# A change to a kernel

A Trainium2 kernel in raw Bass. Each change is traced through the code before it is run; then its result is given, and at the end why.

## The inputs

From the reference program:

~~~python
kernel_name = 'mk_adj_resnorm_d4_adj_r2_5a3117'
~~~

The reference program's inputs, by name, type and shape:

~~~text
x: float32 [8192, 64]
adj: int32 [8192, 8192]
L0_gnn_W: float32 [2, 64, 64]
L0_gnn_lin_w: float32 [2, 128, 32]
L0_gnn_lin_b: float32 [2, 32]
L0_gnn_attn: float32 [2, 32, 1]
L0_gnn_mlp_w: float32 [192, 64]
L0_gnn_mlp_b: float32 [64]
L1_gnn_weight: float32 [128, 64]
L1_gnn_bias: float32 [64]
L2_gnn_weight_w: float32 [64, 64]
L2_gnn_weight_a: float32 [128, 1]
L2_gnn_bias: float32 [64]
L3_gnn_W: float32 [64, 64]
L3_gnn_a: float32 [128, 1]
~~~

## The kernel

This version passes the check below. Parts that the changes do not touch are left out, as marked.

~~~python
from contextlib import ExitStack
import numpy as np
import concourse.bass as bass
from concourse import mybir
F32 = mybir.dt.float32
BF16 = mybir.dt.bfloat16
I32 = mybir.dt.int32
ALU = mybir.AluOpType
ACT = mybir.ActivationFunctionType
AX = mybir.AxisListType.X
P = 128
N = 8192
# ... lines 13 to 18 stand in the diff
NGR = NU
NQ = 4
QC = N // NQ
SLOTS = 16
CH = 5
CAP = CH * P
GW = 1024
GB = N // GW
BIG = 1.0e30
TB = 4
NB = NT // TB
NEG = 9.0e15
# ... lines 31 to 37 stand in the diff
MLP2 = NL * RC
WT = MLP2 + C
A2 = WT + 4 * (C + 1)
LT = A2 + 4
AV = LT + 2 * 2 * C
LB = AV + 2
BLOB = LB + 2 * (C + 1)
WT_OF = {0: 0, 1: 1, 3: 2, 4: 3}
class Count:
    def __init__(self, sem):
        self.sem, self.base, self.turn, self.per, self.k = sem, 0, 0, 0, 0
    def start(self, base, turn, per):
        assert self.k == self.per, (self.k, self.per)
        self.base, self.turn, self.per, self.k = base, turn, per, 0
    def at(self):
        return self.turn * self.per + (self.base + self.k)
def build(nc, x_in, adj_in, blob_in, out):
    adj_t = adj_in.rearrange("(t p) j -> t p j", p=P)
    with ExitStack() as ctx:
        def sb(name, shape, dt):
            return ctx.enter_context(nc.sbuf_tensor(name, shape, dt))
        def sem(name):
            return ctx.enter_context(nc.semaphore(name))
# ... lines 61 to 71 stand in the diff
        arena = sb("arena", [P, ARENA], F32)
        class Place:
            at = 0
        def take(n, dt=F32):
            words = n * (2 if dt == BF16 else 4) // 4
            view = arena[:, Place.at:Place.at + words]
            Place.at += words
            assert Place.at <= ARENA, Place.at
            return view if dt == F32 else view.bitcast(dt)
        vb = take(N)
        s = take(2 * N).rearrange("p (a j) -> p a j", a=2)
        pt = take(2 * TB * P).rearrange("p (a j) -> p a j", a=2)
        nmax, rden = take(2), take(2)
        dense_end = Place.at
        Place.at = 0
# ... lines 87 to 90 left out
        bits = take(GB * UT * SLOTS, I32).rearrange("p (b n) -> p b n", b=GB)
        cand = take(UT * GB * SLOTS).rearrange("p (k b s) -> p k b s", k=UT, b=GB)
        dtmp = take(P, BF16)
        valid = take(UT * SLOTS).rearrange("p (k s) -> p k s", k=UT)
        deg4, end4 = take(UT), take(UT)
        lst = take(UT * LW).rearrange("p (k s) -> p k s", k=UT)
        mtmp = take(CAP)
        mf = take(2 * CAP).rearrange("p (a e) -> p a e", a=2)
        oh = take(UT * CH * SLOTS).rearrange("p (e s) -> p e s", s=SLOTS)
        idx1 = take(UT * CH)
        iota = take(CAP)
        gnum = take(GW)
        below = take(P)
# ... lines 104 to 109 stand in the diff
        dg = take(NT)
        vbias = take(NT * SLOTS).rearrange("p (t s) -> p t s", s=SLOTS)
# ... lines 112 to 124 stand in the diff
        flag = sb("flag", [P, 1], I32)
        stage = take(2 * UT * C).rearrange("p (b k c) -> p b k c", b=2, c=C)
        eb, sq = (take(UT * C).rearrange("p (k c) -> p k c", c=C) for _ in range(2))
# ... lines 128 to 134 stand in the diff
        vec_const = sem("vec_const")
        w_mm = sem("w_mm")
        w_cp = sem("w_cp")
        staged = sem("staged")
        t_turned = sem("t_turned")
        xt_copied = sem("xt_copied")
# ... lines 141 to 146 stand in the diff
        adj_loaded = [sem(f"adj_loaded{r}") for r in range(NQ)]
        conv_loaded = [sem(f"conv_loaded{r}") for r in range(NQ)]
        sparse_const = sem("sparse_const")
# ... lines 150 to 162 left out
        bad_mm = sem("bad_mm")
# ... lines 164 to 169 left out
        gathered = [sem("gathered0"), sem("gathered1")]
        st_ready = sem("st_ready")
        q_made = sem("q_made")
        q_ready = sem("q_ready")
        vp_mm = sem("vp_mm")
        um_ready = sem("um_ready")
        um_mm = sem("um_mm")
        mt_turned = sem("mt_turned")
        mb_copied = sem("mb_copied")
        epi_step = sem("epi_step")
        self_in = sem("self_in")
# ... lines 181 to 187 stand in the diff
        z_ready = sem("z_ready")
        max_ready = sem("max_ready")
        p_ready = sem("p_ready")
        m_ready = sem("m_ready")
# ... lines 192 to 202 left out
        ELUS = [0, 1, 4]
        LAYER_OF = {0: 0, 1: 1, 2: None, 3: 2, 4: 3, 5: 4}
        AFTER = {0: [1], 1: [2, 3], 2: [4], 3: [5], 4: [6]}
        def gats_before(l):
            return sum(k < l for k in GATS)
        def unit_no(n, g):
            return {0: g, 1: g + NGR, 2: g * 2 + 2 * NGR, 3: g * 2 + (2 * NGR + 1)}[n] if n < 4 else g + n * NGR
        def buffer_of(n, b):
            return n - 2 if n in (2, 3) else b
        def has(g):
            return not isinstance(g, int) or 0 <= g < NGR
# ... lines 214 to 224 left out
        def elu_no(l, g):
            return g + ELUS.index(l) * NGR
        def group_of(tensor, g):
            return tensor[:, bass.ds(g * UT, UT), :]
        @block.sync
        def _(sp):
            sp.dma_start(x[:, :, :], x_in.rearrange("(t p) c -> p t c", p=P)).then_inc(x_loaded, 16)
            sp.dma_start(w[0:C + 1, :], blob_in).then_inc(w_loaded, 16)
# ... lines 233 to 239 stand in the diff
                sp.dma_start(tiles_of(out, g), group_of(x, g)).then_inc(out_stored, 16)
            def build_load(t, first):
                for r in range(NQ):
                    if not first:
                        sp.wait_ge(converted, t * NQ + (r + 1 - NQ))
                    sp.dma_start(adjq[:, r, :], adj_t[bass.ds(t, 1), :, r * QC:(r + 1) * QC].rearrange(
                        "a p j -> p (a j)")).then_inc(conv_loaded[r], 16)
            build_load(0, True)
            with sp.Fori(0, NGR) as g:
                store_table(0, g)
            with sp.Fori(1, NT) as t:
                build_load(t, False)
            sp.wait_ge(flag_ready, 1)
            dense = sp.value_load(flag[0:1, 0:1])
            with sp.If(dense):
                for l in range(NL):
                    def load(t, first):
                        for h in range(NQ):
                            if not first:
                                sp.wait_ge(adj_used, t * NQ + (l * NT * NQ + h + 1 - NQ))
# ... lines 260 to 262 left out
                    with sp.Fori(1, NT) as t:
                        load(t, False)
                with sp.Fori(0, NGR) as g:
                    store_result(g)
            with sp.Else():
                for n in (1, 3, 4, 5):
                    with sp.Fori(0, NGR) as g:
                        store_table(n, g)
                with sp.Fori(0, NGR) as g:
                    store_result(g)
                sp.wait_ge(table_stored, NL * NGR * 16)
            sp.wait_ge(out_stored, NGR * 16)
# ... lines 275 to 281 stand in the diff
            pool.wait_ge(const_made, 4)
            pool.affine_select(out=ident[:, :], in_=ident[:, :], compare_op=ALU.not_equal, fill=1.0,
                               base=0, pattern=[[-1, P]], channel_multiplier=1).then_inc(const_made, 1)
            pool.iota(iota, [[1, CAP]], base=0, channel_multiplier=0,
                      allow_small_or_imprecise_dtypes=True).then_inc(sparse_const, 1)
            pool.iota(gnum, [[1 << GB, GW]], base=0, channel_multiplier=0,
                      allow_small_or_imprecise_dtypes=True).then_inc(sparse_const, 1)
            pool.iota(posc, [[P, CH]], base=0, channel_multiplier=1,
# ... lines 290 to 299 stand in the diff
                pool.affine_select(out=sid[:, b, :], in_=sid[:, b, :], compare_op=ALU.not_equal, fill=float(1 << b),
                                   base=0, pattern=[[-1, P]], channel_multiplier=1).then_inc(sparse_const, 1)
            pool.affine_select(out=below, in_=below, compare_op=ALU.is_gt, fill=0.0,
                               base=0, pattern=[[1, P]], channel_multiplier=-1).then_inc(sparse_const, 1)
            pool.wait_ge(flag_ready, 1)
            dense = pool.value_load(flag[0:1, 0:1])
            for l in range(NL):
                with pool.If(dense):
                    pool.nop()
                with pool.Else():
                    pool.wait_ge(table_stored, 16 * NGR * (l + 1))
                    pool.wait_ge(lists_ready, NGR)
# ... lines 312 to 318 stand in the diff
                        for e in range(UT * CH):
                            pool.indirect_dma_start(feat[:, b, e, :], None, tables[l % 2],
                                                    bass.IndirectOffsetOnAxis(ap=ixs[:, b, e:e + 1], axis=0)).then_inc(gathered[b], 16)
# ... lines 322 to 327 left out
        def _(pe):
            pe.wait_ge(w_loaded, 16)
            pe.wait_ge(const_made, 5)
            for l in range(2):
                for k in range(2):
                    mm = pe.matmul(ps[0:C, 0, 2 * l + k:2 * l + k + 1], w[0:HID, LT + (2 * l + k) * C:LT + (2 * l + k + 1) * C],
                                   w[0:HID, AV + l:AV + l + 1], start=True, stop=True)
            mm.then_inc(w_mm, 1)
            pe.wait_ge(w_cp, 1)
            for l in GATS:
# ... lines 338 to 340 left out
                mm = pe.matmul(o, lhs, rhs, start=True, stop=(l >= 2))
                if l < 2:
                    mm = pe.matmul(ps[0:C + 1, 1 + WT_OF[l], 1:2], w[0:HID, LB + l * (C + 1):LB + (l + 1) * (C + 1)],
                                   w[0:HID, AV + l:AV + l + 1], start=False, stop=True)
            mm.then_inc(w_mm, 1)
            pe.wait_ge(w_cp, 2)
            def turn(n, g, b):
# ... lines 348 to 351 left out
                for k in range(UT):
                    mm = pe.matmul(ps[0:C, 7, k * P:(k + 1) * P], stage[:, buffer_of(n, b), k, :], ident[:, :],
                                   start=True, stop=True)
                mm.then_inc(t_turned, 1)
            def product(n, g, b):
                u = unit_no(n, g)
                pe.wait_ge(xt_copied, u + 1)
                if not (isinstance(u, int) and u == 0):
                    pe.wait_ge(proj_used, u - 1 if n in (2, 3) else u)
                l = LAYER_OF[n]
                rhs = w[0:C + 1, MLP2:MLP2 + C] if l is None else w[0:C + 1, l * RC:(l + 1) * RC]
                for k in range(UT):
                    o = ps[:, 1, k * C:(k + 1) * C] if l is None else ps[:, 2 + k // 2, (k % 2) * RC:(k % 2 + 1) * RC]
                    mm = pe.matmul(o,
                                   xt[:, buffer_of(n, b), k * P:(k + 1) * P], rhs, start=True, stop=True)
# ... lines 367 to 377 stand in the diff
                    for b in range(2):
                        unit(2 * i + b, b, False)
                pe.wait_ge(vb_ready, base + NU)
            def aggregate(l):
                if SLOPE[l] is not None:
                    spread(l)
                def tile(t, b, first):
                    if SLOPE[l] is None:
                        pe.wait_ge(m_ready, t + 1)
                    else:
                        pe.wait_ge(p_ready, t + (gats_before(l) * NT + 1))
                    tb = t * NB + l * NT * NB
                    def turned(g):
                        if not (first and g < 2):
                            pe.wait_ge(pt_copied, tb + (g - 1))
                        for k in range(TB):
                            j = g * TB + k
                            mm = pe.transpose(ps[:, g % 2, k * P:(k + 1) * P], s[:, b, j * P:(j + 1) * P], ident[:, :])
                        mm.then_inc(p_turned, 1)
                    def summed(g):
# ... lines 398 to 404 stand in the diff
                    if not (l == 0 and isinstance(t, int) and t < 2):
                        pe.wait_ge(agg_used, t + (l * NT - 1))
                    for g in range(NB):
# ... lines 408 to 412 left out
                with pe.Fori(1, NT // 2) as i:
                    for b in range(2):
                        tile(2 * i + b, b, False)
            def fold(t, b, first):
# ... lines 417 to 419 left out
                for k in range(GB):
                    for h in range(2):
                        mm = pe.matmul(ps[:, h, :], sid[:, k, :], ab[:, b, k * GW + h * 512:k * GW + (h + 1) * 512],
                                       start=(k == 0), stop=(k == GB - 1))
                mm.then_inc(folded, 1)
            def lists(g, first):
# ... lines 426 to 428 left out
                pe.matmul(ps[:, 4, 0:UT], below, deg4, start=True, stop=True).then_inc(base_mm, 1)
                for k in range(UT):
                    pe.wait_ge(mf_ready, g * UT + (k + 1))
                    for c in range(CH):
                        mm = pe.matmul(ps[:, 5, (k * CH + c) * LW:(k * CH + c + 1) * LW],
                                       mf[:, k % 2, c * P:(c + 1) * P], lst[:, k, :], start=True, stop=True)
                    mm.then_inc(list_mm, 1)
            def build_group(g, first, last):
                for k in range(UT):
                    if not (last and k == UT - 1):
                        fold(g * UT + (k + 1), (k + 1) % 2, False)
# ... lines 440 to 455 stand in the diff
                        gn = g + (gats_before(l) * NGR + 1)
                        pe.wait_ge(q_ready, gn)
# ... lines 458 to 484 stand in the diff
                    if l == 1 and has(g - 2):
                        turn(3, g - 2, b)
                        product(3, g - 2, b)
                    if l < NL - 1 and has(g - 1):
                        turn(AFTER[l][0], g - 1, 1 - b)
                        product(AFTER[l][0], g - 1, 1 - b)
                if gat:
# ... lines 492 to 496 left out
            product(0, 1, 1)
            with pe.Fori(1, NGR // 2) as i:
# ... lines 499 to 512 stand in the diff
                with pe.If(dense):
                    aggregate(l)
# ... lines 515 to 525 left out
        def _(act):
            def put(n, g, b):
# ... lines 528 to 532 left out
                act.activation(stage[:, buffer_of(n, b), :, :], group_of(hid if n in (1, 2) else x, g), ACT.Copy).then_inc(staged, 1)
            def take_turned(n, g, b):
# ... lines 535 to 538 left out
                act.activation(xt[0:C, buffer_of(n, b), :], ps[0:C, 7, :], ACT.Copy).then_inc(xt_copied, 1)
            def elu_exp_of(l, g):
                act.wait_ge(elu_in, elu_no(l, g) + 1)
                act.activation(eb, eb, ACT.Exp).then_inc(elu_exp, 1)
            def aggregate(l):
                gat = SLOPE[l] is not None
                gb = gats_before(l) * NT
                if gat:
                    base = gats_before(l) * NU
                    with act.Fori(0, NU // 2) as i:
                        for b in range(2):
                            act.wait_ge(vb_summed, 2 * i + (base + b + 1))
                            act.activation(vb[:, bass.ds((2 * i + b) * UT * P, UT * P)], ps[:, b, :], ACT.Copy).then_inc(vb_ready, 1)
                    act.wait_ge(vb_ready, base + NU)
                def scores(t, b, first):
                    if not first:
                        act.wait_ge(pt_used, (t + (l * NT - 1)) * NB)
                    act.activation(s[:, b, :], vb[:, :], ACT.Identity, bias=own[:, bass.ds(t, 1)]).then_inc(z_ready, 1)
                def tile(t, b, first):
                    if gat:
                        act.wait_ge(max_ready, t + (gb + 1))
                        act.activation(s[:, b, :], s[:, b, :], ACT.Exp, bias=nmax[:, b:b + 1]).then_inc(p_ready, 1)
                    tb = t * NB + l * NT * NB
                    for g in range(NB):
# ... lines 563 to 565 left out
                        act.activation(pt[:, g % 2, :], ps[:, g % 2, :], ACT.Copy).then_inc(pt_copied, 1)
# ... lines 567 to 578 left out
                if gat:
                    scores(NT - 1, 1, False)
                tile(NT - 2, 0, False)
                tile(NT - 1, 1, False)
            def convert(t, b, first):
                for r in range(NQ):
# ... lines 585 to 587 left out
                    act.activation(ab[:, b, r * QC:(r + 1) * QC], adjq[:, r, :], ACT.Copy,
                                   accum_out=rs[:, bass.ds(t, 1), r]).then_inc(converted, 1)
# ... lines 590 to 609 stand in the diff
                        put(3, g - 2, b)
                        take_turned(3, g - 2, b)
                    if l < NL - 1 and has(g - 1):
                        put(AFTER[l][0], g - 1, 1 - b)
                        take_turned(AFTER[l][0], g - 1, 1 - b)
                if gat:
# ... lines 616 to 637 left out
            for l in range(NL):
                with act.If(dense):
                    aggregate(l)
                    with act.Fori(0, NGR // 2) as i:
                        for b in range(2):
                            if l in ELUS:
                                elu_exp_of(l, 2 * i + b)
# ... lines 645 to 648 left out
                            elif l not in ELUS:
# ... lines 650 to 653 left out
        def _(dve):
            dense_count = Count(dense_step)
# ... lines 656 to 661 stand in the diff
                ins.then_inc(count.sem, 1)
                count.k += 1
                dve.wait_ge(count.sem, count.at())
            def dlink(ins):
                link(ins, dense_count)
            def blink(ins):
                link(ins, build_count)
            def slink(ins):
                link(ins, sparse_count)
            def elink(ins):
                link(ins, epi_count)
            def plink(ins):
# ... lines 674 to 676 left out
            dve.tensor_copy(a2[:, :, :], ps[0:C, 0, 0:4].rearrange("p (l k) -> p l k", l=2)).then_inc(w_cp, 1)
# ... lines 678 to 681 left out
            dve.wait_ge(const_made, 5)
            def take_products(n, g, stored=False):
                l = LAYER_OF[n]
                if stored and l > 0:
                    dve.wait_ge(table_stored, 16 * NGR * l)
                dve.wait_ge(proj_done, unit_no(n, g) + 1)
                halves = [group_of(v, g).rearrange("p (a k) c -> p a k c", k=2) for v in (res, x, tab)]
                both = ps[:, 2:4, 0:2 * RC].rearrange("p a (k c) -> p a k c", k=2)
                if l is None:
                    dve.tensor_tensor(group_of(res, g), ps[:, 1, 0:UT * C].rearrange("p (k c) -> p k c", c=C),
                                      group_of(res, g), ALU.add).then_inc(proj_used, 1)
# ... lines 693 to 701 stand in the diff
                    base = gats_before(l) * NU
                    def diagonals(q, b, first):
                        if not first:
                            dve.wait_ge(vb_summed, q + (base - 1))
                        for k in range(UT):
                            d = dve.tensor_scalar(pt[:, b, k * P:(k + 1) * P], ident[:, :],
# ... lines 708 to 713 stand in the diff
                        for b in range(2):
                            diagonals(2 * i + b, b, False)
                def edges(t, b):
                    if gat:
                        dve.wait_ge(z_ready, t + (gats_before(l) * NT + 1))
                        dlink(dve.scalar_tensor_tensor(out=s[:, b, :], in0=s[:, b, :], scalar=SLOPE[l], in1=s[:, b, :],
                                                      op0=ALU.mult, op1=ALU.max))
                    elif not (isinstance(t, int) and t < 2):
                        dve.wait_ge(pt_used, (t + (l * NT - 1)) * NB)
                    for h in range(NQ):
                        dve.wait_ge(adj_loaded[h], t * 16 + (l * NT + 1) * 16)
                        sh = s[:, b, h * QC:(h + 1) * QC]
                        if gat:
                            m = adjq[:, h, :].bitcast(F32)
                            dlink(dve.tensor_scalar(m, adjq[:, h, :], 0, NEG, ALU.is_gt, ALU.mult))
                            dve.scalar_tensor_tensor(out=sh, in0=m, scalar=-NEG, in1=sh,
                                                     op0=ALU.add, op1=ALU.add).then_inc(adj_used, 1)
                        else:
                            dve.tensor_scalar(sh, adjq[:, h, :], 1, None, ALU.is_equal).then_inc(adj_used, 1)
                    dve.wait_ge(adj_used, t * NQ + (l * NT * NQ + NQ))
# ... lines 734 to 740 stand in the diff
                    dve.tensor_scalar(hid[:, bass.ds(t, 1), :].rearrange("p a c -> p (a c)"), ps[:, 2 + b, 0:C],
                                      rden[:, b:b + 1], None, ALU.mult).then_inc(agg_used, 1)
                base = gats_before(l) * NT * (2 + NQ) + (l - gats_before(l)) * NT
                per = 2 + NQ if gat else 1
                dense_count.start(base, 0, per - 1)
                edges(0, 0)
                dense_count.start(base - 1, 1, per)
                edges(1, 1)
                divided(0, 0)
                with dve.Fori(1, NT // 2) as i:
                    for b in range(2):
                        dense_count.start(base - 1, 2 * i + b, per)
# ... lines 753 to 756 left out
                dve.wait_ge(agg_used, (l + 1) * NT)
            def cut_diagonal(t, b):
# ... lines 759 to 764 left out
                dve.tensor_tensor(blk, blk, dtmp, ALU.subtract).then_inc(diag_cut, 1)
# ... lines 766 to 768 left out
            def code_keys(t, k):
# ... lines 770 to 774 left out
                dve.tensor_tensor(keyb, keyb, code, ALU.add).then_inc(code_used, 1)
# ... lines 776 to 782 left out
            def build_lists(g):
# ... lines 784 to 811 left out
                dve.tensor_reduce(deg4, valid, AX, ALU.add).then_inc(deg_ready, 1)
                dve.wait_ge(base_mm, g + 1)
                base = ps[:, 4, 0:UT]
# ... lines 815 to 819 left out
                for k in range(UT):
# ... lines 821 to 825 left out
                    dve.scalar_tensor_tensor(out=mf[:, k % 2, :], in0=iota, scalar=end4[:, k:k + 1], in1=mtmp,
                                             op0=ALU.is_lt, op1=ALU.mult).then_inc(mf_ready, 1)
# ... lines 828 to 833 left out
                all3 = [P, UT * CH, SLOTS]
# ... lines 835 to 839 left out
                dve.tensor_scalar(idx[:, ne], idx1, -1.0, None, ALU.add).then_inc(lists_ready, 1)
            def judged():
# ... lines 842 to 849 left out
                dve.tensor_reduce(badn, bad, AX, ALU.add).then_inc(bad_ready, 1)
                dve.wait_ge(bad_mm, 1)
                dve.tensor_copy(flag[:, :], ps[:, 4, 0:1]).then_inc(flag_ready, 1)
# ... lines 853 to 861 left out
            def normed(g, plink):
# ... lines 863 to 877 left out
                dve.tensor_tensor(group_of(x, g), r, yr.unsqueeze(2).to_broadcast(bc), ALU.mult).then_inc(nodes_ready, 1)
# ... lines 879 to 882 left out
            def post_first(l, g):
# ... lines 884 to 888 left out
                if l < 2:
                    plink(dve.tensor_scalar(sq, group_of(x, g), L0_MIX, L0_MIX - 1.0, ALU.mult, ALU.add))
                    dve.scalar_tensor_tensor(out=h, in0=h, scalar=1.0 - L0_MIX, in1=sq,
                                             op0=ALU.mult, op1=ALU.add).then_inc(nodes_ready, 1)
                    return
                if l == 4:
                    plink(dve.scalar_tensor_tensor(out=group_of(res, g), in0=h, scalar=-1.0, in1=group_of(res, g),
                                                   op0=ALU.add, op1=ALU.add))
                else:
                    plink(dve.tensor_tensor(group_of(res, g), h, group_of(res, g), ALU.add))
                normed(g, plink)
            def post_second(l, g):
                if l == 1:
                    second_count.start(0, g, LN_LINKS)
                    take_products(2, g)
                    normed(g, lambda ins: link(ins, second_count))
            def sparse(l):
# ... lines 906 to 956 stand in the diff
                    wself = ws if gat else dg[:, n]
                    dve.tensor_tensor(part, tab[:, n, 0:C], wself.unsqueeze(2).to_broadcast([P, UT, C]), ALU.mult)
                    dve.wait_ge(sum_mm, g + (l * NGR + 1))
                    sums = ps[:, 6, 0:UT * TC].rearrange("p (k c) -> p k c", k=UT)
                    elink(dve.tensor_tensor(rd, sums[:, :, C + 1], wself, ALU.add))
                    elink(dve.reciprocal(rd, rd))
                    elink(dve.tensor_tensor(part, part, sums[:, :, 0:C], ALU.add))
                    o = dve.tensor_tensor(group_of(hid, g), part, rd.unsqueeze(2).to_broadcast([P, UT, C]), ALU.mult)
                    if l in ELUS:
# ... lines 966 to 968 left out
                        o.then_inc(sum_used, 1)
                        dve.wait_ge(sum_used, sum_base + g + 1)
# ... lines 971 to 1001 stand in the diff
            with dve.Fori(1, NGR - 1) as g:
                build_group(g, False)
# ... lines 1004 to 1007 left out
            for l in range(NL):
                with dve.If(dense):
                    aggregate(l)
                    with dve.Fori(0, NGR) as g:
                        if l in ELUS:
# ... lines 1013 to 1019 left out
def packed(i):
    f = {k: np.asarray(v) for k, v in i.items()}
    blob = np.zeros((C + 1, BLOB), np.float32)
    tables = [f["L0_gnn_W"][0], f["L0_gnn_W"][1], f["L1_gnn_weight"][:C], f["L2_gnn_weight_w"], f["L3_gnn_W"]]
    rest = [f["L0_gnn_mlp_w"][:C], f["L0_gnn_mlp_w"][C:2 * C], f["L1_gnn_weight"][C:], None, None]
# ... lines 1025 to 1056 left out
~~~

## The check

Each version is built for the chip and then run in the instruction-level simulator with its race detector on. The run must end, and the outputs must be finite and agree with the reference within bounds. A version can fail by a data race, a semaphore race, a deadlock, NaN or inf, wrong values, a read of memory that it has not written, or a refusal by the build. The simulator fills memory that was never written with NaN and refuses most reads of bytes that still belong to an earlier tile.

## Change 1, to the kernel above

~~~diff
--- before.py
+++ after.py
@@ -13,6 +13,7 @@
 C = 64
 NT = N // P
 TC = C + 2
+TW = TC + 3
 RC = TC + C
 UT = 4
 NU = NT // UT
@@ -31,7 +32,7 @@
 EPS = 1e-5
 HID = 32
 LW = SLOTS + 2
-ARENA = 25640
+ARENA = 25720
 L0_MIX = 0.2
 SLOPE = [0.2, 0.2, None, 0.01, 0.2]
 NL = len(SLOPE)
@@ -61,11 +62,10 @@
         x = sb("nodes", [P, NT, C], F32)
         res = sb("res", [P, NT, C], F32)
         hid = sb("hid", [P, NT, C], F32)
-        tab = sb("tab", [P, NT, TC], F32)
+        tab = sb("tab", [P, NT, TW], F32)
         own = sb("own", [P, NT], F32)
         w = sb("w", [P, BLOB], F32)
         ident = sb("ident", [P, P], F32)
-        ones = sb("ones", [P, P], F32)
         xt = sb("xt", [C + 1, 2, UT * P], F32)
         a2 = sb("a2", [C, 2, 2], F32)
         adjq = sb("adjq", [P, NQ, QC], I32)
@@ -104,6 +104,7 @@
         identb = take(P, BF16)
         sid = take(GB * P, BF16).rearrange("p (b c) -> p b c", b=GB)
         posc = take(CH)
+        ones = take(P)
         rs = take(NT * NQ).rearrange("p (t r) -> p t r", r=NQ)
         rsum, tot, bad, base_of, endall, deg, dgb = (take(NT) for _ in range(7))
         badn = take(1)
@@ -112,13 +113,21 @@
         idx = take(NT * CH, I32)
         rowi, slot = take(NT * CH), take(NT * CH)
         ixs = take(2 * UT * CH, I32).rearrange("p (a e) -> p a e", a=2)
-        feat = take(2 * UT * CH * TC).rearrange("p (a e c) -> p a e c", a=2, c=TC)
-        mb = arena[:, 0:UT * CAP]
-        st = arena[:, UT * CAP:3 * UT * CAP].rearrange("p (a e i) -> p a e i", a=2, i=P)
-        q = take(UT * CH * SLOTS).rearrange("p (e s) -> p e s", s=SLOTS)
-        vs = take(UT * SLOTS).rearrange("p (k s) -> p k s", k=UT)
+        feat = take(2 * UT * CH * TW).rearrange("p (a e c) -> p a e c", a=2, c=TW)
+        lists_end, Place.at = Place.at, 0
+        mb = take(UT * CAP, BF16)
+        st = take(2 * UT * CAP, BF16).rearrange("p (a e i) -> p a e i", a=2, i=P)
+        fp = take(3 * UT * CH * TC, BF16).rearrange("p (r e c) -> p r e c", r=3, c=TC)
+        assert Place.at <= 2 * N // 2, Place.at
+        Place.at = lists_end
+        iotab = take(P, BF16)
+        q = take(UT * CH * SLOTS, BF16).rearrange("p (e s) -> p e s", s=SLOTS)
+        qv = take(UT * CH * SLOTS * 3, BF16).rearrange("p (e s r) -> p e s r", s=SLOTS, r=3)
+        vs = take(UT * SLOTS)
+        ues = take(UT * CH * 2).rearrange("p (e a) -> p e a", a=2)
+        mrow, mtmp3 = take(UT), take(UT)
         vself, vmax, zr, zs, ws = (take(UT) for _ in range(5))
-        um = take(2 * UT).rearrange("p (k a) -> p k a", a=2)
+        um = take(2 * UT * 3, BF16).rearrange("p (k a r) -> p k a r", a=2, r=3)
         we = take(UT * CH)
         rd = take(UT)
         part = take(UT * C).rearrange("p (k c) -> p k c", c=C)
@@ -128,7 +137,7 @@
         mean, var, yr, yt = (take(UT) for _ in range(4))
         yi = take(UT, I32)
         ps = ctx.enter_context(nc.psum_tensor("ps", [P, 8, 512], F32))
-        tables = [nc.dram_tensor(f"table{k}", (N, TC), F32, kind="Internal").ap() for k in range(2)]
+        tables = [nc.dram_tensor(f"table{k}", (N, TW), F32, kind="Internal").ap() for k in range(2)]
         x_loaded = sem("x_loaded")
         w_loaded = sem("w_loaded")
         const_made = sem("const_made")
@@ -141,6 +150,7 @@
         proj_done = sem("proj_done")
         proj_used = sem("proj_used")
         nodes_ready = sem("nodes_ready")
+        ones_made = sem("ones_made")
         diag_made = sem("diag_made")
         vb_summed = sem("vb_summed")
         vb_ready = sem("vb_ready")
@@ -181,7 +191,13 @@
         self_exp = sem("self_exp")
         edge_in = sem("edge_in")
         edge_exp = sem("edge_exp")
+        scaled_ready = sem("scaled_ready")
+        hi_made = sem("hi_made")
+        rest_ready = sem("rest_ready")
+        mid_made = sem("mid_made")
         fs_ready = sem("fs_ready")
+        score_step = sem("score_step")
+        table_ready = sem("table_ready")
         sum_mm = sem("sum_mm")
         sum_used = sem("sum_used")
         adj_used = sem("adj_used")
@@ -233,7 +249,7 @@
             def tiles_of(dram, g):
                 return dram.rearrange("(t p) c -> t p c", p=P)[bass.ds(g * UT, UT), :, :].rearrange("t p c -> p t c")
             def store_table(n, g):
-                sp.wait_ge(proj_used, unit_no(n, g) + 1)
+                sp.wait_ge(table_ready, g + (LAYER_OF[n] * NGR + 1))
                 sp.dma_start(tiles_of(tables[LAYER_OF[n] % 2], g), group_of(tab, g)).then_inc(table_stored, 16)
             def store_result(g):
                 sp.wait_ge(nodes_ready, unit_no(6, g) + (1 - NGR))
@@ -275,7 +291,7 @@
         @block.gpsimd
         def _(pool):
             pool.memset(ident[:, :], 0.0).then_inc(const_made, 1)
-            pool.memset(ones[:, :], 1.0).then_inc(const_made, 1)
+            pool.memset(ones, 1.0).then_inc(const_made, 1)
             pool.memset(tab[:, :, C + 1:C + 2], 1.0).then_inc(const_made, 1)
             pool.wait_ge(const_made, 3)
             pool.memset(xt[C:C + 1, :, :], 1.0).then_inc(const_made, 1)
@@ -290,10 +306,12 @@
                       allow_small_or_imprecise_dtypes=True).then_inc(sparse_const, 1)
             pool.iota(lst[:, :, SLOTS + 1], [[0, UT]], base=1, channel_multiplier=1,
                       allow_small_or_imprecise_dtypes=True).then_inc(sparse_const, 1)
+            pool.iota(iotab, [[1, P]], base=0, channel_multiplier=0,
+                      allow_small_or_imprecise_dtypes=True).then_inc(sparse_const, 1)
             pool.memset(identb, 0.0).then_inc(sparse_const, 1)
             pool.memset(sid, 0.0).then_inc(sparse_const, 1)
             pool.memset(below, 1.0).then_inc(sparse_const, 1)
-            pool.wait_ge(sparse_const, 7)
+            pool.wait_ge(sparse_const, 8)
             pool.affine_select(out=identb, in_=identb, compare_op=ALU.not_equal, fill=1.0,
                                base=0, pattern=[[-1, P]], channel_multiplier=1).then_inc(sparse_const, 1)
             for b in range(GB):
@@ -312,7 +330,7 @@
                     def gather(g, i, b, first):
                         if not first:
                             pool.wait_ge(gathered[b], i * (16 * UT * CH) + l * (NGR // 2) * 16 * UT * CH)
-                            pool.wait_ge(sum_mm, g + (l * NGR - 1))
+                            pool.wait_ge(fs_ready, g + (l * NGR - 1))
                         pool.tensor_copy(ixs[:, b, :], idx[:, bass.ds(g * UT * CH, UT * CH)]).then_inc(idx_staged, 1)
                         pool.wait_ge(idx_staged, g + (l * NGR + 1))
                         pool.sem_inc(waited_pool, 1)
@@ -367,11 +385,12 @@
                 mm.then_inc(proj_done, 1)
             def spread(l):
                 base = gats_before(l) * NU
+                pe.wait_ge(ones_made, gats_before(l) + 1)
                 def unit(q, b, first):
                     pe.wait_ge(diag_made, q + (base + 1))
                     if not first:
                         pe.wait_ge(vb_ready, q + (base - 1))
-                    pe.matmul(ps[:, b, :], ones[:, :], pt[:, b, :], start=True, stop=True).then_inc(vb_summed, 1)
+                    pe.matmul(ps[:, b, :], s[:, 0, 0:P], pt[:, b, :], start=True, stop=True).then_inc(vb_summed, 1)
                 unit(0, 0, l == 0)
                 unit(1, 1, l == 0)
                 with pe.Fori(1, NU // 2) as i:
@@ -398,7 +417,7 @@
                         pe.wait_ge(pt_copied, tb + (g + 1))
                         for k in range(TB):
                             j = g * TB + k
-                            mm = pe.matmul(ps[:, 2 + b, 0:TC], pt[:, g % 2, k * P:(k + 1) * P], tab[:, j, :],
+                            mm = pe.matmul(ps[:, 2 + b, 0:TC], pt[:, g % 2, k * P:(k + 1) * P], tab[:, j, 0:TC],
                                            start=(j == 0), stop=(j == NT - 1))
                         mm.then_inc(pt_used, 1)
                     turned(0)
@@ -440,16 +459,16 @@
                 lists(g, first)
             def sparse(l):
                 gat = SLOPE[l] is not None
-                banks = [0]
+                banks = [0] if l == 1 else [0, 1]
                 def turned_rows(g, b):
                     pe.wait_ge(st_ready, g + (l * NGR + 1))
                     for c in range(CH):
                         m = g * CH + (gats_before(l) * NGR * CH + c)
-                        if not (isinstance(m, int) and m == 0):
-                            pe.wait_ge(mb_copied, m)
+                        if not (isinstance(m, int) and m < len(banks)):
+                            pe.wait_ge(mb_copied, m + (1 - len(banks)))
                         for k in range(UT):
-                            mm = pe.transpose(ps[:, banks[c % len(banks)], k * P:(k + 1) * P],
-                                              st[:, b, c * UT + k, :], ident[:, :])
+                            mm = pe.matmul(ps[:, banks[c % len(banks)], k * P:(k + 1) * P],
+                                           st[:, b, c * UT + k, :], identb, start=True, stop=True)
                         mm.then_inc(mt_turned, 1)
                 def turn_of(g, i, b):
                     if gat and has(g):
@@ -458,27 +477,29 @@
                         for k in range(UT):
                             for c in range(CH):
                                 e = k * CH + c
-                                mm = pe.matmul(ps[:, 4, k * SLOTS:(k + 1) * SLOTS], st[:, b, e, :], q[:, e, :],
+                                mm = pe.matmul(ps[:, 4, k * SLOTS * 3:(k + 1) * SLOTS * 3], st[:, b, e, :],
+                                               qv[:, e, :, :].rearrange("p s r -> p (s r)"),
                                                start=(c == 0), stop=(c == CH - 1))
                         mm.then_inc(vp_mm, 1)
                         pe.wait_ge(mb_copied, g * CH + (gats_before(l) * NGR + 1) * CH)
                         pe.wait_ge(um_ready, gn)
                         for e in range(UT * CH):
-                            mm = pe.matmul(ps[:, 5, e * 2:(e + 1) * 2], mb[:, e * P:(e + 1) * P], um[:, e // CH, :],
+                            mm = pe.matmul(ps[:, 5, e * 6:(e + 1) * 6], mb[:, e * P:(e + 1) * P],
+                                           um[:, e // CH, :, :].rearrange("p a r -> p (a r)"),
                                            start=True, stop=True)
                         mm.then_inc(um_mm, 1)
-                        pe.wait_ge(fs_ready, gn)
-                    elif has(g):
+                    if has(g):
                         pe.wait_ge(st_ready, g + (l * NGR + 1))
-                        pe.wait_ge(gathered[b], i * (16 * UT * CH) + (l * (NGR // 2) + 1) * 16 * UT * CH)
-                        if has(g - 1):
+                        pe.wait_ge(fs_ready, g + (l * NGR + 1))
+                        if not gat and has(g - 1):
                             pe.wait_ge(sum_used, g + sum(k < l for k in range(NL) if k not in ELUS) * NGR)
                     if has(g):
                         for k in range(UT):
                             for c in range(CH):
                                 e = k * CH + c
-                                mm = pe.matmul(ps[:, 6, k * TC:(k + 1) * TC], st[:, b, e, :], feat[:, b, e, :],
-                                               start=(c == 0), stop=(c == CH - 1))
+                                for r in range(3):
+                                    mm = pe.matmul(ps[:, 6, k * TC:(k + 1) * TC], st[:, b, e, :], fp[:, r, e, :],
+                                                   start=(c == 0 and r == 0), stop=(c == CH - 1 and r == 2))
                         mm.then_inc(sum_mm, 1)
                     if gat and has(g + 1):
                         turned_rows(g + 1, 1 - b)
@@ -499,14 +520,14 @@
                 for b in range(2):
                     turn(0, 2 * i + b, b)
                     product(0, 2 * i + b, b)
-            pe.wait_ge(sparse_const, 16 + 1)
+            pe.wait_ge(sparse_const, 17 + 1)
             fold(0, 0, True)
             build_group(0, True, False)
             with pe.Fori(1, NGR - 1) as g:
                 build_group(g, False, False)
             build_group(NGR - 1, False, True)
             pe.wait_ge(bad_ready, 1)
-            pe.matmul(ps[:, 4, 0:1], ones[:, :], badn, start=True, stop=True).then_inc(bad_mm, 1)
+            pe.matmul(ps[:, 4, 0:1], ones, badn, start=True, stop=True).then_inc(bad_mm, 1)
             pe.wait_ge(flag_ready, 1)
             dense = pe.value_load(flag[0:1, 0:1])
             for l in range(NL):
@@ -590,20 +611,33 @@
             def sparse(l):
                 gat = SLOPE[l] is not None
                 gb = gats_before(l) * NGR
-                banks = [0]
+                banks = [0] if l == 1 else [0, 1]
                 def copy_rows(g):
                     for c in range(CH):
                         act.wait_ge(mt_turned, g * CH + (gb * CH + c + 1))
                         act.activation(mb[:, c * UT * P:(c + 1) * UT * P], ps[:, banks[c % len(banks)], :],
                                        ACT.Copy).then_inc(mb_copied, 1)
+                def split(g, i, b):
+                    gn = g + (l * NGR + 1)
+                    if gat:
+                        act.wait_ge(scaled_ready, g + (gb + 1))
+                    else:
+                        act.wait_ge(gathered[b], i * (16 * UT * CH) + (l * (NGR // 2) + 1) * 16 * UT * CH)
+                    if not (l == 0 and isinstance(g, int) and g == 0):
+                        act.wait_ge(sum_mm, g + l * NGR)
+                    act.activation(fp[:, 0, :, :], feat[:, b, :, 0:TC], ACT.Copy).then_inc(hi_made, 1)
+                    act.wait_ge(rest_ready, gn)
+                    act.activation(fp[:, 1, :, :], feat[:, b, :, 0:TC], ACT.Copy).then_inc(mid_made, 1)
                 def turn_of(g, i, b):
-                    if l in ELUS and has(g - 1):
-                        elu_exp_of(l, g - 1)
                     if gat and has(g):
                         act.wait_ge(self_in, g + (gb + 1))
                         act.activation(ws, ws, ACT.Exp).then_inc(self_exp, 1)
                         act.wait_ge(edge_in, g + (gb + 1))
                         act.activation(we, we, ACT.Exp).then_inc(edge_exp, 1)
+                    if l in ELUS and has(g - 1):
+                        elu_exp_of(l, g - 1)
+                    if has(g):
+                        split(g, i, b)
                     if gat and has(g + 1):
                         copy_rows(g + 1)
                     if l == 1 and has(g - 2):
@@ -656,6 +690,7 @@
             build_count = Count(build_step)
             sparse_count = Count(sparse_step)
             epi_count = Count(epi_step)
+            score_count = Count(score_step)
             post_count = Count(vec_step)
             second_count = Count(second_step)
             def link(ins, count):
@@ -693,9 +728,19 @@
                     dve.wait_ge(proj_used, unit_no(n, g) + 1)
                     return
                 dve.tensor_tensor(halves[0], both[:, :, :, TC:RC], halves[0 if n == 1 else 1], ALU.add)
+                score_count.start(l * NGR * 3, g, 3)
+                clink = lambda ins: link(ins, score_count)
                 dve.tensor_copy(halves[2][:, :, :, 0:C + 1], both[:, :, :, 0:C + 1])
                 dve.tensor_copy(own[:, bass.ds(g * UT, UT)].rearrange("p (a k) -> p a k", k=2),
                                 both[:, :, :, C + 1]).then_inc(proj_used, 1)
+                dve.wait_ge(proj_used, unit_no(n, g) + 1)
+                v, hi, mid, lo = (tab[:, bass.ds(g * UT, UT), c] for c in (C, C + 2, C + 3, C + 4))
+                top = lambda o, a: dve.tensor_scalar(o.bitcast(I32), a.bitcast(I32), 16, 16, ALU.logical_shift_right,
+                                                     ALU.logical_shift_left)
+                clink(top(hi, v))
+                clink(dve.tensor_tensor(lo, v, hi, ALU.subtract))
+                clink(top(mid, lo))
+                dve.tensor_tensor(lo, lo, mid, ALU.subtract).then_inc(table_ready, 1)
             def aggregate(l):
                 gat = SLOPE[l] is not None
                 if gat:
@@ -708,6 +753,7 @@
                                                   tab[:, bass.ds(q * UT + k, 1), C:C + 1].rearrange(
                                                       "p a c -> p (a c)"), None, ALU.mult)
                         d.then_inc(diag_made, 1)
+                    dve.memset(s[:, 0, 0:P], 1.0).then_inc(ones_made, 1)
                     diagonals(0, 0, l == 0)
                     diagonals(1, 1, l == 0)
                     with dve.Fori(1, NU // 2) as i:
@@ -734,7 +780,7 @@
                     if gat:
                         dve.tensor_reduce(nmax[:, b:b + 1], s[:, b, :], AX, ALU.max, negate=True).then_inc(max_ready, 1)
                     else:
-                        dve.tensor_copy(nmax[:, b:b + 1], ones[:, 0:1]).then_inc(m_ready, 1)
+                        dve.tensor_copy(nmax[:, b:b + 1], ident[:, 0:1]).then_inc(m_ready, 1)
                 def divided(t, b):
                     dve.wait_ge(pt_used, (t + (l * NT + 1)) * NB)
                     dlink(dve.reciprocal(rden[:, b:b + 1], ps[:, 2 + b, C + 1:TC]))
@@ -906,51 +952,74 @@
                 gat = SLOPE[l] is not None
                 gb = gats_before(l) * NGR
                 f_of = lambda b: feat[:, b, :, :]
-                def prep(g, b):
-                    for e in range(UT * CH):
-                        o = dve.tensor_scalar(st[:, b, e, :], iota[:, 0:P], rowi[:, bass.ds(g * UT * CH + e, 1)], None,
+                def prep(g, b, half):
+                    for e in range(half * UT * CH // 2, (half + 1) * UT * CH // 2):
+                        o = dve.tensor_scalar(st[:, b, e, :], iotab, rowi[:, bass.ds(g * UT * CH + e, 1)], None,
                                               ALU.is_equal)
+                    if half == 0:
+                        return
                     o.then_inc(st_ready, 1)
                     if gat:
                         all3 = [P, UT * CH, SLOTS]
+                        if not (isinstance(g, int) and g + gb == 0):
+                            dve.wait_ge(q_ready, g + gb)
                         dve.tensor_tensor(q, iota[:, 0:SLOTS].unsqueeze(1).to_broadcast(all3),
                                           slot[:, bass.ds(g * UT * CH, UT * CH)].unsqueeze(2).to_broadcast(all3),
                                           ALU.is_equal).then_inc(q_made, 1)
                 def edge_scores(g, i, b):
                     dve.wait_ge(q_made, g + (gb + 1))
                     dve.wait_ge(gathered[b], i * (16 * UT * CH) + (l * (NGR // 2) + 1) * 16 * UT * CH)
-                    all3 = [P, UT * CH, SLOTS]
-                    dve.tensor_tensor(q, q, f_of(b)[:, :, C:C + 1].to_broadcast(all3), ALU.mult).then_inc(q_ready, 1)
+                    all4 = [P, UT * CH, SLOTS, 3]
+                    dve.tensor_tensor(qv, q.unsqueeze(3).to_broadcast(all4),
+                                      f_of(b)[:, :, C + 2:C + 5].unsqueeze(2).to_broadcast(all4),
+                                      ALU.mult).then_inc(q_ready, 1)
+                def parts(o, a):
+                    slink(dve.tensor_copy(o[:, :, 0], a))
+                    slink(dve.tensor_tensor(mtmp3, a, o[:, :, 0], ALU.subtract))
+                    slink(dve.tensor_copy(o[:, :, 1], mtmp3))
+                    return dve.tensor_tensor(o[:, :, 2], mtmp3, o[:, :, 1], ALU.subtract)
                 def row_max(g):
                     n = bass.ds(g * UT, UT)
                     vown, u = tab[:, n, C], own[:, n]
                     dve.tensor_tensor(vself, vown, dgb[:, n], ALU.add)
+                    parts(um[:, :, 0, :], u)
                     dve.wait_ge(vp_mm, g + (gb + 1))
-                    slink(dve.tensor_tensor(vs, ps[:, 4, 0:UT * SLOTS].rearrange("p (k s) -> p k s", k=UT), vbias[:, n, :], ALU.add))
-                    slink(dve.tensor_reduce(vmax, vs, AX, ALU.max))
+                    slink(dve.tensor_reduce(vs, ps[:, 4, 0:UT * SLOTS * 3].rearrange("p (j r) -> p j r", r=3), AX, ALU.add))
+                    vs3 = vs.rearrange("p (k s) -> p k s", k=UT)
+                    slink(dve.tensor_tensor(vs3, vs3, vbias[:, n, :], ALU.add))
+                    slink(dve.tensor_reduce(vmax, vs3, AX, ALU.max))
                     slink(dve.tensor_tensor(vmax, vmax, vself, ALU.max))
                     slink(dve.tensor_tensor(zr, u, vmax, ALU.add))
-                    dve.scalar_tensor_tensor(out=um[:, :, 1], in0=zr, scalar=SLOPE[l], in1=zr, op0=ALU.mult, op1=ALU.max)
-                    dve.tensor_copy(um[:, :, 0], u).then_inc(um_ready, 1)
+                    slink(dve.scalar_tensor_tensor(out=mrow, in0=zr, scalar=SLOPE[l], in1=zr, op0=ALU.mult, op1=ALU.max))
+                    parts(um[:, :, 1, :], mrow).then_inc(um_ready, 1)
                 def self_scores(g):
                     n = bass.ds(g * UT, UT)
                     slink(dve.tensor_tensor(zs, own[:, n], tab[:, n, C], ALU.add))
                     slink(dve.scalar_tensor_tensor(out=zs, in0=zs, scalar=SLOPE[l], in1=zs, op0=ALU.mult, op1=ALU.max))
-                    slink(dve.tensor_tensor(zs, zs, um[:, :, 1], ALU.subtract))
+                    slink(dve.tensor_tensor(zs, zs, mrow, ALU.subtract))
                     dve.tensor_scalar(ws, zs, 0.0, None, ALU.min).then_inc(self_in, 1)
                 def edge_inputs(g, b):
-                    ue = ps[:, 5, 0:2 * UT * CH].rearrange("p (e a) -> p e a", a=2)
+                    ue = ps[:, 5, 0:2 * UT * CH * 3].rearrange("p (e a r) -> p e a r", a=2, r=3)
                     dve.wait_ge(um_mm, g + (gb + 1))
-                    slink(dve.tensor_tensor(we, ue[:, :, 0], f_of(b)[:, :, C], ALU.add))
+                    slink(dve.tensor_reduce(ues, ue, AX, ALU.add))
+                    slink(dve.tensor_tensor(we, ues[:, :, 0], f_of(b)[:, :, C], ALU.add))
                     slink(dve.scalar_tensor_tensor(out=we, in0=we, scalar=SLOPE[l], in1=we, op0=ALU.mult, op1=ALU.max))
-                    slink(dve.tensor_tensor(we, we, ue[:, :, 1], ALU.subtract))
+                    slink(dve.tensor_tensor(we, we, ues[:, :, 1], ALU.subtract))
                     dve.tensor_scalar(we, we, 0.0, None, ALU.min).then_inc(edge_in, 1)
                 def scaled(g, b):
                     n = bass.ds(g * UT, UT)
                     dve.wait_ge(edge_exp, g + (gb + 1))
-                    f = f_of(b)
-                    dve.tensor_tensor(f, f, we.unsqueeze(2).to_broadcast([P, UT * CH, TC]), ALU.mult).then_inc(fs_ready, 1)
+                    f = f_of(b)[:, :, 0:TC]
+                    dve.tensor_tensor(f, f, we.unsqueeze(2).to_broadcast([P, UT * CH, TC]), ALU.mult).then_inc(scaled_ready, 1)
+                    dve.wait_ge(self_exp, g + (gb + 1))
                     slink(dve.tensor_tensor(ws, ws, dg[:, n], ALU.mult))
+                def rest(g, b):
+                    dve.wait_ge(hi_made, g + (l * NGR + 1))
+                    f = f_of(b)[:, :, 0:TC]
+                    dve.tensor_tensor(f, f, fp[:, 0, :, :], ALU.subtract).then_inc(rest_ready, 1)
+                def last_part(g, b):
+                    dve.wait_ge(mid_made, g + (l * NGR + 1))
+                    dve.tensor_tensor(fp[:, 2, :, :], f_of(b)[:, :, 0:TC], fp[:, 1, :, :], ALU.subtract).then_inc(fs_ready, 1)
                 def summed(g):
                     epi_count.start(l * NGR * 3 + sum(k < l for k in ELUS) * NGR, g, 3 + (l in ELUS))
                     n = bass.ds(g * UT, UT)
@@ -971,31 +1040,37 @@
                 sum_base = sum(k < l for k in range(NL) if k not in ELUS) * NGR
                 def turn_of(g, i, b):
                     if gat and has(g):
-                        sparse_count.start(gats_before(l) * NGR * 11, g, 11)
+                        sparse_count.start(gats_before(l) * NGR * 20, g, 20)
                         edge_scores(g, i, b)
                     if has(g - 1):
                         summed(g - 1)
                     if gat and has(g):
                         row_max(g)
-                    if has(g + 1):
-                        prep(g + 1, 1 - b)
-                    if gat and has(g):
                         self_scores(g)
                         edge_inputs(g, b)
                     if l < NL - 1 and has(g - VEC_LAG[l]):
                         take_products(AFTER[l][-1], g - VEC_LAG[l], True)
                     if gat and has(g):
                         scaled(g, b)
+                    if has(g + 1):
+                        prep(g + 1, 1 - b, 0)
+                    if has(g):
+                        rest(g, b)
+                    if has(g + 1):
+                        prep(g + 1, 1 - b, 1)
+                    if has(g):
+                        last_part(g, b)
                     if has(g - 2):
                         post_second(l, g - 2)
                     if has(g - 1):
                         post_first(l, g - 1)
-                prep(0, 0)
+                prep(0, 0, 0)
+                prep(0, 0, 1)
                 pipelined(dve, turn_of, VEC_LAG[l])
             dve.wait_ge(x_loaded, 16)
             with dve.Fori(0, NGR) as g:
                 take_products(0, g)
-            dve.wait_ge(sparse_const, 17)
+            dve.wait_ge(sparse_const, 18)
             build_count.start(0, 0, 1)
             cut_diagonal(0, 0)
             build_group(0, False)
~~~

### Trace

1. Diff in order.
- TW = 69. ARENA goes 25640 to 25720. `tab` is 69 wide. SBUF tensor `ones` goes and an arena `ones` comes.
- `feat` is 69 wide. `mb`, `st` and the new `fp` are bf16 views from arena word 0. New: iotab, bf16 q, qv, ues, mrow, mtmp3, and um in three parts.
- DRAM tables are 69 wide. There are seven new semaphores.
- SP waits `table_ready`. Pool gains one iota, so its `sparse_const` wait is 8. Gather waits `fs_ready`.
- PE: spread reads `s`; banks are [0,1] except in l=1; qv, um and fp matmuls; the final constant wait is 18.
- ACT: `split`, and the elu exp is moved. DVE: score parts, halved prep, rest, last_part, 20 links.

2. Space. Bytes per partition: x, res, hid 49152; tab 17664; own 256; w 1366*4 = 5464; ident 512; xt 4096; a2 16; adjq 32768; arena 102880; flag 4. The sum is 212812. The Trainium skill's SBUF page gives about 208 KiB usable, 212992. It fits with 180 bytes left; rounding each tensor up to 32 bytes gives 212864.

3. Arena. Dense needs 8192+16384+1024+4 = 25604 words. Printed sparse takes after the omitted ones sum to 13718, leaving 12002 for the omitted lines, with `ab` taking 8192. Those lines are not shown, so the assert cannot be fully formed. The low views are mb 1280 + st 2560 + fp 1980 = 5820 words, under 8192, so they stay in the old `ab` area. Does anything still read `ab`? Sparse starts after `flag_ready`, which follows `bad_mm`, which PE issues after all folds.

4. Constants. Pool's first batch is iota, gnum, posc, lst, iotab, identb, sid, below = 8. Then come identb 1, sid 8, below 1: 18. PE and DVE wait 18. Values 0..127 are exact in bf16. Arena `ones` is read by PE only for `badn`, before `flag_ready`.

5. Dense ones. `dve.memset(s[:, 0, 0:P], 1.0).then_inc(ones_made, 1)`, and PE waits `gats_before(l) + 1`. Could ACT overwrite `s` under a spread matmul? ACT first waits `vb_summed` for every unit and `vb_ready` base+NU. The previous layer's transposes precede `pt_used`, which `divided` awaited. `ident[:, 0:1]` only fills a dummy in the non-GAT layer. `stage` overlaps `s`; its PE reads precede `proj_done`, which DVE took before the next diagonals.

6. Score parts. `proj_used` is waited before `v` is read. There are three clinks: hi, lo, mid. `score_count.start(l * NGR * 3, g, 3)`: l=0, g=0 waits 1,2,3; g=7 waits 22..24; l=1, g=0 waits 49..51. AFTER[l][-1] gives layers 1,2,3,4 in order, and n=2 returns earlier. Truncation leaves 8+8+8 bits, so each part is exact in bf16. The last op increments `table_ready`, and SP waits g+l*16+1. Every one of the 69 columns is then written: 0..64 by copy, 65 by Pool's memset, 66..68 here. The shifts act on int32 bits, which raw-bit mode keeps exact.

7. qv. The shape is [P,20,16,3], three free dims, as `both[:, :, :, TC:RC]` already uses. `q` is 0/1 and the parts are bf16 values, so products are exact. PE of g-1 has finished reading qv, since row_max(g-1) waited `vp_mm`. q is rewritten after `q_ready` at g+gb: prep(1) waits 1, and edge_scores(0) already gave it.

8. PSUM. Bank 4 holds 4*48 = 192 columns, bank 5 holds 20*6 = 120, bank 6 holds 264. Bank 4 rewriting waits `q_ready`, after DVE's linked reads; bank 5 likewise waits `um_ready`. For bank 6, GAT layers drop no protection: `fs_ready` of g comes after summed(g-1), whose bank reads are elinked. Groups run one after another, so a start flag clears no open sum.

9. Banks 0 and 1. Within a group c = 0..4 uses 0,1,0,1,0. Wait for m is `mb_copied` m-1: m=2 needs 1, m=4 needs 3. Suspicion: m=5 is bank 0 again, as m=4 was, yet its wait is only 4. PE has already passed `pe.wait_ge(mb_copied, g * CH + (gats_before(l) * NGR + 1) * CH)`, value 5 for g=0, before `turned_rows(1, ..)`. That holds at g=7 (40) and at layer starts. Bank 1's other sparse user, product(2), occurs in l=1, where banks is [0].

10. Link count: first parts 3; reduce, bias, max, max, add, slope 6; second parts 3; self_scores 3; edge_inputs 4; scaled 1. Total 20, matching `start(..., g, 20)`. mrow is linked before its readers. um of g-1 was read before `um_mm`, which edge_inputs(g-1) awaited.

11. Feature split. ACT waits `scaled_ready`, or `gathered[b]` without GAT, then `sum_mm` g+l*16 (the previous group's matmuls), and writes fp[0]. DVE waits `hi_made` and subtracts; ACT waits `rest_ready` and writes fp[1]; DVE waits `mid_made` and writes fp[2], then `fs_ready`. So fp[2]'s overwrite inherits the `sum_mm` order. `scaled` writes f before `scaled_ready`, so DVE's reread is ordered through ACT.

12. Feat reuse. Pool waits `fs_ready` g+l*16-1; g=2 gives 1, group 0's last_part. PE no longer reads feat. At a later layer's start `table_stored` covers this too: its last store depends on products made after last_part(15). The row stride follows TW in both table and feat.

13. st. prep(g+1) writes st[1-b], last read by group g-1's sum; summed(g-1) waited `sum_mm` earlier in that turn. mb is overwritten by copy_rows(g+1) after `mt_turned`, which follows PE's um matmuls. The TensorE page says matmuls complete in program order.

14. Deadlock. Turn g: DVE gives elu_in(g-1), self_in, edge_in; ACT answers self, edge, elu, then splits. DVE scales, emits rest, then `st_ready` g+1, then fs_ready. PE sums, turns g+1, then takes product(g-1), whose nodes come from post_first later in the same DVE turn. ACT copies rows g+1 before put(g-1), and PE turns those rows before that product. Taken products lag by VEC_LAG; that line and the elu wait's exact place are omitted. Turn 0 needs `sum_mm` of no group of its own layer, and turn 16 still has summed(15), elu(15) and post steps. No cycle shows.

15. Operands. Both sides of every sparse matmul are bf16: st/identb, st/qv, mb/um, st/fp. PSUM output is fp32. Three rounded parts keep about 24 bits, so values should hold.

16. Weighing. Nothing printed fails. The riskiest new access is the second transpose bank across a group boundary, closed by PE's full `mb_copied` wait in step 9. Residual doubt lies in the arena sum and the tight SBUF total. The forecast is a pass.

Verdict before the run: it passes the check (chance of passing: 80 in 100).

### Result

The version was refused by the build.

~~~text
AssertionError: ran out of SBUF while allocating tensor flag (dt.int32[128, 1]); need 4B, have 0B (base=229344, top=229344)
  line 1130, in kernel: build(nc, *args, out)
  line 134, in build: flag = sb("flag", [P, 1], I32)
  line 59, in sb: return ctx.enter_context(nc.sbuf_tensor(name, shape, dt))
~~~

## Trying a fix

The message says `flag` needs 4B with base and top both 229344, so nothing remains. Rounded up to 32 bytes, the tensors before `flag` sum to 212832; base stands 16512 above that, 128 more than the 16 KiB scratch, and top is 32 below 224 KiB. Step 2 counted neither. The change widens `tab` by 768 and `ARENA` by 320 while dropping `ones` saves 512: 576 more, all of it through `TW` and `ARENA = 25720`. A repair can free one 32-byte slot. Cutting the arena rests on left-out takes. `a2` holds 16 bytes in its own slot and serves the weight prologue, likely read only between `w_cp` 1 and `w_mm` 2. Node tensor `hid` is idle then, so `a2` can be its view.

~~~diff
--- before.py
+++ after.py
@@ -68,5 +68,5 @@
         ident = sb("ident", [P, P], F32)
         xt = sb("xt", [C + 1, 2, UT * P], F32)
-        a2 = sb("a2", [C, 2, 2], F32)
+        a2 = hid[0:C, 0, 0:4].rearrange("p (l k) -> p l k", l=2)
         adjq = sb("adjq", [P, NQ, QC], I32)
         arena = sb("arena", [P, ARENA], F32)
~~~

Dropping the `a2` tensor lowers the base to 229312, so 32 bytes remain and `flag` fits even when rounded. `hid` is first written with node results, long after DVE waits for the weight products that read `a2`, and those results then cover the borrowed words. The open risks are left-out uses of `a2`, the arena assertion for the takes after `flag`, which the build had not yet reached, and faults in the much changed sparse path. A pass is more likely than not. Chance of passing: 77 in 100.

The patched version passed the check.

The pass confirms that the memory freed from `a2` makes room for `flag`, and that the arena takes behind it fit in 25720 words; the patched version was not run on a chip. The patch cures the fault and gives up only the separate storage of `a2`. That its readers finish before `hid` is written rested on left-out lines, a guess that the race detector did not contradict.

## Why change 1 failed

The deciding rule is that each tensor must fit between the build's base and its top, and it comes from the message, not from the rounded 208 KiB of the Trainium skill's SBUF page. No printed line explains the 128 bytes at the base or the 32 at the top; they are likely reserved by the builder. Before the change the SBUF tensors, `ones` among them, took 576 bytes less, and that room held `flag`.

On a chip. The build refuses this version, so no program exists and nothing reaches a chip.

The trace in hindsight. Step 2 went wrong: "It fits with 180 bytes left; rounding each tensor up to 32 bytes gives 212864." Its sums are right. The fault lies in the limit: the page says about 208 KiB, and the step took exactly 212992 as usable, leaving 128 bytes after rounding. The message shows 160 bytes that this account lacks, so the true result was 32 bytes too many.

The printed code gave grounds for doubt. The margin after rounding was about 0.06 percent of an approximate figure. Step 16 did name "the tight SBUF total" as residual doubt, yet ranked the PSUM bank crossing as the riskiest access and gave 80.

Step 3's 13718 and 25604 words recount correctly. Its open question, whether the arena is large enough for its views, is settled by the patched version, which passed with `ARENA` unchanged.

To carry over. When a change takes more bytes of SBUF than it frees, add up the bytes with rounding, and treat a remainder of only a hundred bytes or so against the approximate 208 KiB as unproven space. Check also whether the arena constant exceeds what its views take, and whether a small tensor that is used only at the start can share a larger one.
